# A change to a kernel

A Trainium2 kernel in raw Bass. Each change is traced through the code before it is run; then its result is given, and at the end why.

## The inputs

From the reference program:

~~~python
kernel_name = 'mk_seq_preln_d1_jaxref_r4_1ec1fd'
~~~

The reference program's inputs, by name, type and shape:

~~~text
L0_attn_u: float32 [2, 4096, 256]
L0_attn_W_in: float32 [4640, 256]
L0_attn_conv_w: float32 [4352, 4]
L0_attn_conv_b: float32 [4352]
L0_attn_z_bias: float32 [256]
L0_attn_D: float32 [32]
L0_attn_W_out: float32 [256, 256]
L0_ffn_weight: float32 [256, 256]
L0_ffn_bias: float32 [256]
L0_ffn_delta_w: float32 [256, 8]
L0_ffn_delta_act: float32 [1]
~~~

## The kernel

This version passes the check below. Parts that the changes do not touch are left out, as marked.

~~~python
from contextlib import ExitStack
import concourse.bass as bass
from concourse import mybir
ALU = mybir.AluOpType
ACT = mybir.ActivationFunctionType
F32, F16, BF16, I32 = mybir.dt.float32, mybir.dt.float16, mybir.dt.bfloat16, mybir.dt.int32
AX = mybir.AxisListType
P = 128
D = 256
KT = D // P
NH = 32
HD = D // NH
NS = 64
# ... lines 14 to 16 left out
NSUB = T // P
NP = NH // 2
TAPS = 4
HALO = 4
QUART = NH // 2 // NSUB
# ... lines 22 to 32 left out
CH_B, CH_C, CH_Z, CH_A = D, D + NH * NS, D + 2 * NH * NS, 2 * D + 2 * NH * NS
PARTS = [(0, 0), (0, 1), (1, 0)]
class Steps:
    def __init__(self, sem, names, lead=0):
        self.sem, self.names, self.lead = sem, names.split(), lead
    def after(self, name, turn):
        return (turn + self.lead) * len(self.names) + self.names.index(name) + 1
    def turns(self, n):
        return (n + self.lead) * len(self.names)
class Dmas:
    def __init__(self, sem):
        self.sem = sem
    def done(self, n):
        return n * 16 + 16
def build(nc, u, w_in, conv_w, conv_b, z_bias, d_skip, w_out, f_w, f_b, f_dw, f_da, constf, constb, out):
# ... lines 48 to 54 left out
    with ExitStack() as ctx:
# ... lines 56 to 59 left out
        wpair_d = nc.dram_tensor("wpair_d", [NP + 2, P, 2 * KT * 2 * P], F16).ap()
        par_d = nc.dram_tensor("par_d", [NP + 2, P, 10], F32).ap()
        cs_d = nc.dram_tensor("cs_d", [NBLK, NH, 3, T], BF16).ap()
        ecs_d = nc.dram_tensor("ecs_d", [NBLK, NH, T], F32).ap()
# ... lines 64 to 67 left out
        selh = CF[0:NH, 128:256]
        maskj = CF[0:NH, 256:272]
        csreset = CF[0:NH, 272:272 + P]
# ... lines 71 to 74 left out
        WX = sb("WX", [P, 2, KT, 2, P], F16)
        WZ = sb("WZ", [P, 2, KT, 2, P], F16)
        WA = sb("WA", [P, 2, KT, 2, P], F16)
        PX = sb("PX", [P, 2, 5])
        UZ = sb("UZ", [P, 2])
        UA = sb("UA", [P, 2])
# ... lines 81 to 84 left out
        FBP = sb("FBP", [3, D], BF16)
        UT = [sb(f"UT{e}", [P, KT, 2, HALO + T], F16) for e in range(2)]
        X = [sb(f"X{e}", [P, NSUB, D]) for e in range(2)]
        WDT = [sb(f"WDT{e}", [P, NSUB, NH]) for e in range(2)]
# ... lines 89 to 94 left out
        LNA = [sb("UA_in", [P, D]), sb("XN", [P, D]), sb("STA", [P, 6]), sb("MVA", [P, 2]),
# ... lines 96 to 98 left out
        AB = sb("AB", [NH, 8, P])
        CSP = sb("CSP", [NH, 3, P], BF16)
        DM = sb("DM", [NH, NP, 2])
# ... lines 102 to 128 left out
        WR = [sb(f"WR{e}", [P, 2, D]) for e in range(2)]
        CWR = [sb(f"CWR{e}", [P, 2, 5]) for e in range(2)]
        WS = sb("WS", [P, 4, 2])
        WHL = [sb(f"WHL{e}", [P, 2, KT, 2, P], F16) for e in range(2)]
        WPAR = [sb(f"WPAR{e}", [P, 2, 5]) for e in range(2)]
# ... lines 134 to 139 left out
        FBS = sb("FBS", [1, 3, D], BF16)
# ... lines 141 to 146 left out
        psW = psT[:, D:D + NH]
        psQ = psT[:, D + NH:D + NH + P].bitcast(BF16)
        psN = ps[3][:, 0, 0:P]
        psO = ps[3][:, 0, P:P + D]
        psD0 = ps[3][:, 0, P + D:P + D + NH]
        psU = ps[3][:, 1, 0:D]
        psX = ps[3][:, 1, 0:2 * HX]
        psA = ps[3][0:NH, 1, 2 * HX:2 * HX + P]
        ld_const, ld_fb = sem("ld_const"), sem("ld_fb")
        ld_w = [sem("ld_w0"), sem("ld_w1")]
        ld_u, ld_uc = sem("ld_u"), sem("ld_uc")
        st_w = [Dmas(sem("st_w0")), Dmas(sem("st_w1"))]
# ... lines 159 to 164 left out
        zeroed = sem("zeroed")
        w_dve = Steps(sem("w_dve"), "max floor expo scale undo scaled high low cw par", lead=2)
        w_pe = Steps(sem("w_pe"), "transposed")
        o_dve = Steps(sem("o_dve"), "wout amax floor expo inv step inv2 xs clip bits clamp up q wq wq2 wq3 "
                                    "p1 r1 p2 r2 p3 b1 s1 b2 s2 b3")
# ... lines 170 to 172 left out
        a_dve = Steps(sem("a_dve"), "stats aggr eps norm ut_low x20 x10 x00 x21 x11 x01 "
                                    "relu dt cs tail dm p1 r1 p2 r2 p3 d0", lead=1)
        a_act = Steps(sem("a_act"), "ut_high x30 x31 abs z0 z1 ez lz sig e ln wd ecs x_tok wdt", lead=1)
        a_pe = Steps(sem("a_pe"), "ut x a z x_tok wdt d0", lead=1)
        a_pool = Steps(sem("a_pool"), "rstd xs gate", lead=1)
        f_pe = Steps(sem("f_pe"), "b c", lead=2)
        f_act = Steps(sem("f_act"), "b3 b c3 c", lead=2)
        f_dve = Steps(sem("f_dve"), "b1 b c1 c", lead=2)
        f_pool = Steps(sem("f_pool"), "b xd xw c", lead=2)
        b_pe = Steps(sem("b_pe"), "b_tok n scores0 decay scores", lead=2)
        y_pe = Steps(sem("y_pe"), "y", lead=2)
        b_act = Steps(sem("b_act"), "b_tok l", lead=2)
        y_act = Steps(sem("y_act"), "y", lead=2)
        b_dve = Steps(sem("b_dve"), "carry dat scan sp save m", lead=2)
        c_dve = Steps(sem("c_dve"), "res stats aggr eps norm amax floor expo inv step xs clip bits clamp up q "
                                    "xq out", lead=1)
        c_act = Steps(sem("c_act"), "xqt", lead=1)
# ... lines 190 to 195 stand in the diff
        def run_blocks(engine, quarter, last, start=None):
            def begin(b, p):
                if start is not None:
                    start(b, p)
            begin(1, 1)
            quarter(0, 0, 0, c=False, rest=False, first=True)
            with engine.Fori(1, NSUB) as i:
                quarter(0, i, 0, c=False, rest=False)
            begin(2, 0)
            quarter(1, 0, 1, rest=False)
            with engine.Fori(1, NSUB) as i:
                quarter(1, i, 1)
            if NBLK > 4:
                with engine.Fori(0, (NBLK - 4) // 2) as k:
                    for p in range(2):
                        begin(k * 2 + 3 + p, 1 - p)
                        with engine.Fori(0, NSUB) as i:
                            quarter(k * 2 + 2 + p, i, p)
            begin(NBLK - 1, 1)
            with engine.Fori(0, NSUB) as i:
                quarter(NBLK - 2, i, 0)
            with engine.Fori(0, NSUB) as i:
# ... lines 218 to 220 left out
        def _(sync):
            for dmas in (st_out, st_cs, *st_w, *st_y):
                sync.sem_inc(dmas.sem, dmas.done(0))
# ... lines 224 to 234 left out
            sync.dma_start(FDW[:, :, :], f_dw.rearrange("(k p) c -> p k c", p=P)).then_inc(ld_const, 16)
            sync.dma_start(FDA[:, :], f_da.rearrange("(a b) -> a b", a=1).broadcast_to([P, 1])).then_inc(ld_const, 16)
            sync.dma_start(FB[:, :], f_b.rearrange("(a n) -> a n", a=1)).then_inc(ld_const, 16)
            for e in range(2):
                sync.dma_start(ROWS[e][0:6, :], constb[0:6, 768:768 + T]).then_inc(ld_const, 16)
                sync.dma_start(ROWM[e][6:12, :, :, :].rearrange("r s h l -> r (s h l)"),
                               constb[6:12, 768 + T:768 + 2 * T]).then_inc(ld_const, 16)
            def load_rows(e, base0, base1, turn):
                sync.wait_ge(w_dve.sem, w_dve.turns(turn - 1))
                for tile, rows in enumerate((base0, base1)):
                    sync.dma_start(WR[e][:, tile, :], w_in[rows]).then_inc(ld_w[e], 16)
            def load_conv(e, base0, base1):
                for tile, rows in enumerate((base0, base1)):
                    sync.dma_start(CWR[e][:, tile, 0:4], conv_w[rows]).then_inc(ld_w[e], 16)
                    sync.dma_start(CWR[e][:, tile, 4:5],
# ... lines 250 to 284 stand in the diff
                               wpair_d[s]).then_inc(ld_wp[e], 16)
                sync.wait_ge(f_dve.sem, f_dve.after("c", g - 2))
                sync.dma_start(PAR[e][:, :, :].rearrange("p a b -> p (a b)"), par_d[s]).then_inc(ld_wp[e], 16)
            def load_rows_of(e, g):
                sync.wait_ge(b_pe.sem, b_pe.after("decay", g - 2))
                rows = cs_d.rearrange("n h a t -> (n h) a t")[bass.ds(g * 2, 2)]
                sync.dma_start(ROWS[e][6:12, :], rows.rearrange("h a t -> (h a) t")).then_inc(ld_rows[e], 16)
                for half in range(2):
                    sync.dma_start(ROWM[e][half * 3:half * 3 + 3, :, :, :],
                                   rows.rearrange("h a (s c l) -> c a s h l", s=NSUB, c=2)[half]
                                   ).then_inc(ld_rows[e], 16)
            def store_y(e, g):
                sync.wait_ge(y_act.sem, y_act.after("y", g))
                sync.dma_start(y_d[g], YSB[e][:, :]).then_inc(st_y[e].sem, 16)
            def load_a(t):
                src = u_v[t % (NBLK * NSUB)]
                sync.wait_ge(a_dve.sem, a_dve.after("norm", t - 1))
                sync.dma_start(LNA[0][:, :], src).then_inc(ld_u, 16)
            def store_sums(b, i, t):
                cols = bass.ds(i * P, P)
                sync.wait_ge(a_dve.sem, a_dve.after("p3", t))
                sync.dma_start(cs_d[b][:, :, cols], CSP[:, :, :]).then_inc(st_cs.sem, 16)
                sync.dma_start(ecs_d[b][:, cols], AB[:, 6, :]).then_inc(st_cs.sem, 16)
            def load_c(b, i, t):
                for e in range(2):
                    sync.wait_ge(st_y[e].sem, st_y[e].done(b * (NP // 2) + NP // 2))
# ... lines 311 to 323 left out
            def quarter(b, i, p, a=True, c=True, rest=True, first=False):
                t, j, g = b * NSUB + i, i * QUART, b * NP + i * QUART
                for s in range(QUART):
                    e = s % 2
                    if s == 0:
                        sync.wait_ge(st_cs.sem, st_cs.done((b + 1) * (NSUB * CS_DMAS)))
                    load_rows_of(e, g + s)
                    if s == 1 and a:
                        load_a(t + NSUB + 1)
                    if not (first and s < 2):
                        store_y(e, g + s - 2)
                    if s == 1 and c:
                        load_c(b - 1, i, t - NSUB)
                    load_weights(e, j + s + 2, g + s + 2)
                    if s == 3 and a:
# ... lines 339 to 350 stand in the diff
            run_blocks(sync, quarter, last)
            load_c(NBLK - 1, 0, T_LAST)
            store_c(T_LAST - 1)
            with sync.Fori(1, NSUB) as i:
                load_c(NBLK - 1, i, i + T_LAST)
                store_c(i + (T_LAST - 1))
            store_c(T_LAST + NSUB - 1)
            for e in range(2):
                sync.wait_ge(ld_wp[e], (NG // 2 + 1) * (WP_DMAS * 16))
            sync.wait_ge(st_out.sem, st_out.done(NBLK * NSUB))
        def norm_stats(dve, steps, turn, buffers):
            src, _, st, mv, ve, _ = buffers
            nc.vector.bn_stats(st[:, :], src[:, :]).then_inc(steps.sem, 1)
            dve.wait_ge(steps.sem, steps.after("stats", turn))
            nc.vector.memset(ve[:, :], EPS)
            nc.vector.bn_aggr(mv[:, :], st[:, :]).then_inc(steps.sem, 1)
            dve.wait_ge(steps.sem, steps.after("aggr", turn))
            nc.vector.tensor_tensor(ve[:, :], ve[:, :], mv[:, 1:2], ALU.add).then_inc(steps.sem, 1)
        def norm_apply(dve, steps, turn, buffers, root):
            src, dst, _, mv, _, rstd = buffers
            dve.wait_ge(root.sem, root.after("rstd", turn))
            nc.vector.tensor_scalar(dst[:, :], src[:, :], mv[:, 0:1], rstd[:, :], ALU.subtract, ALU.mult
                                    ).then_inc(steps.sem, 1)
        def quantise(dve, steps, turn, src, n, down, begin=True, end=True):
            def then(ins, name):
                ins.then_inc(steps.sem, 1)
                dve.wait_ge(steps.sem, steps.after(name, turn))
# ... lines 378 to 381 left out
            if begin:
# ... lines 383 to 389 left out
                dve.wait_ge(steps.sem, steps.after("inv", turn))
# ... lines 391 to 393 left out
                else:
                    dve.wait_ge(steps.sem, steps.after("step", turn))
# ... lines 396 to 403 left out
        def conv_taps(dve, steps, turn, tap, par, dst, names):
            for k, name in zip(reversed(range(len(names))), names):
                nc.vector.scalar_tensor_tensor(dst, tap(k), par[:, k:k + 1], dst,
                                               ALU.mult, ALU.add).then_inc(steps.sem, 1)
                if k:
                    dve.wait_ge(steps.sem, steps.after(name, turn))
        def halves(ap):
            return ap.rearrange("p (h t) -> p h t", h=2)
        def pair_tap(ps_tile):
            return lambda k: ps_tile[:, :, k + 1:k + 1 + HT]
        def x_tap(ct):
            return lambda k: psX[:, ct * HX + k + 1:ct * HX + k + 1 + P]
        @blk.vector
        def _(dve):
            v = nc.vector
            for t in (*UT, SST, D0, *WR):
                v.memset(t[:], 0.0)
            for t in (*XD, *XW, SP[0]):
                v.memset(t[:], 0.0)
            v.memset(SP[1][:], 0.0).then_inc(zeroed, 1)
            dve.sem_inc(w_dve.sem, w_dve.turns(0))
            dve.sem_inc(c_dve.sem, c_dve.turns(0))
            def prepare(e, turn, loads, dst, undo, par):
                def then(ins, name):
                    ins.then_inc(w_dve.sem, 1)
                    dve.wait_ge(w_dve.sem, w_dve.after(name, turn))
                dve.wait_ge(ld_w[e], loads)
                amax, rs = WS[:, 0, :], WS[:, 1, :]
                then(v.tensor_reduce(amax, WR[e][:, :, :], AX.X, ALU.max, apply_absolute_value=True), "max")
                then(v.tensor_scalar(amax, amax, TINY, None, ALU.max), "floor")
                then(v.tensor_scalar(amax.bitcast(I32), amax.bitcast(I32), EXPONENT, None, ALU.bitwise_and), "expo")
                then(v.tensor_scalar(rs.bitcast(I32), amax.bitcast(I32), -1.0, float((254 + W_EXP) << 23),
                                     ALU.mult, ALU.add), "scale")
                then(v.tensor_scalar(undo.bitcast(I32), amax.bitcast(I32), float(-((W_EXP + 10) << 23)), None,
                                     ALU.add), "undo")
                then(v.tensor_tensor(QX[:, 0:512].rearrange("p (a b) -> p a b", a=2), WR[e][:, :, :],
                                     rs.unsqueeze(2).broadcast_to([P, 2, D]), ALU.mult), "scaled")
                dve.wait_ge(w_pe.sem, w_pe.after("transposed", turn))
                t = ps[0][:, 0, :].rearrange("p (t k m) -> p t k m", t=2, k=KT)
                then(v.tensor_copy(dst[:, :, :, 0, :], t), "high")
                then(v.tensor_tensor(dst[:, :, :, 1, :], t, dst[:, :, :, 0, :], ALU.subtract), "low")
                if par is None:
                    dve.sem_inc(w_dve.sem, 2)
                else:
                    v.tensor_tensor(par[:, :, 0:4], CWR[e][:, :, 0:4], undo.unsqueeze(2).broadcast_to([P, 2, 4]),
# ... lines 449 to 462 stand in the diff
            dve.wait_ge(ld_const, N_CONST * 16)
            dve.wait_ge(o_pe.sem, o_pe.after("wout", 0))
            v.tensor_copy(WOT[:, :, :], ps[1][:, 0, :].rearrange("p (a b) -> p a b", a=2)).then_inc(o_dve.sem, 1)
            dve.wait_ge(o_act.sem, o_act.after("up", 0))
            quantise(dve, o_dve, 0, FW[:, :], 2 * NQB, FS[:, 2, 0:2 * NQB])
            wq = QX[:, 0:512].rearrange("p (n q) -> p n q", q=QB)
            then(v.tensor_tensor(wq, wq, QE[:, 2, 0:2 * NQB].unsqueeze(2).broadcast_to([P, 2 * NQB, QB]),
                                 ALU.mult), "wq")
            then(v.tensor_tensor(wq, wq, FS[:, 1, 0:2 * NQB].unsqueeze(2).broadcast_to([P, 2 * NQB, QB]),
                                 ALU.mult), "wq2")
            then(v.tensor_scalar(QX[:, 0:512], QX[:, 0:512], FS[:, 1, 2 * NQB:2 * NQB + 1], None, ALU.mult), "wq3")
            dve.wait_ge(o_pe.sem, o_pe.after("wq", 0))
            t = ps[2][:, 0, :].rearrange("p (a b) -> p a b", a=2)
            r = QM[:, 0:512].rearrange("p (a b) -> p a b", a=2)
            then(v.tensor_copy(WQT[:, :, 0, :], t), "p1")
            then(v.tensor_tensor(r, t, WQT[:, :, 0, :], ALU.subtract), "r1")
            then(v.tensor_copy(WQT[:, :, 1, :], r), "p2")
            then(v.tensor_tensor(r, r, WQT[:, :, 1, :], ALU.subtract), "r2")
            then(v.tensor_copy(WQT[:, :, 2, :], r), "p3")
            then(v.tensor_copy(FBS[:, 0, :], FB[:, :]), "b1")
            then(v.tensor_tensor(FBR[:, 0, :], FB[:, :], FBS[:, 0, :], ALU.subtract), "s1")
# ... lines 484 to 489 stand in the diff
            def conv_b(e, g):
                dve.wait_ge(f_pool.sem, f_pool.after("b", g))
                conv_taps(dve, f_dve, g, pair_tap(psB), PAR[e][:, 0, :], halves(BC[e][:, 0, :]), ("b1", "b"))
            def conv_c(e, g):
                dve.wait_ge(f_pool.sem, f_pool.after("c", g))
                conv_taps(dve, f_dve, g, pair_tap(psC), PAR[e][:, 1, :], halves(BC[e][:, 1, :]), ("c1", "c"))
            def back(e, slot, d_slot, g):
                def after(name):
                    dve.wait_ge(b_dve.sem, b_dve.after(name, g))
                v.tensor_scalar(DAT[:, :, 0], SST[:, slot, :], keep[:, at(g)], None, ALU.mult).then_inc(b_dve.sem, 1)
                dve.wait_ge(b_pe.sem, b_pe.after("n", g))
                for h in range(2):
                    n_t = psN[h * NS:(h + 1) * NS, :].rearrange("n (c h p) -> n h c p", h=2, p=HD)
                    i = v.tensor_copy(DAT[h * NS:(h + 1) * NS, :, 1:NC + 1].rearrange("n p c -> n c p"), n_t[:, h])
                i.then_inc(b_dve.sem, 1)
                after("dat")
# ... lines 506 to 519 left out
            def halo(b, p):
                dve.wait_ge(a_dve.sem, a_dve.after("ut_low", b * NSUB - 1))
# ... lines 522 to 524 left out
            def a_then(t):
                def then(ins, name):
                    ins.then_inc(a_dve.sem, 1)
                    dve.wait_ge(a_dve.sem, a_dve.after(name, t))
                return then
            def a_stats(t):
                dve.wait_ge(ld_u, t * 16 + 16)
                norm_stats(dve, a_dve, t, LNA)
            def a_low(p, i, t):
                dve.wait_ge(a_pe.sem, a_pe.after("ut", t))
                dve.wait_ge(a_act.sem, a_act.after("ut_high", t))
                cols = bass.ds(i * P + HALO, P)
                v.scalar_tensor_tensor(UT[p][:, :, 1, cols], psU.rearrange("p (k t) -> p k t", k=KT), U_SCALE,
                                       UT[p][:, :, 0, cols], ALU.mult, ALU.subtract).then_inc(a_dve.sem, 1)
            def a_conv(t, ct):
                dve.wait_ge(a_act.sem, a_act.after("abs", t))
                conv_taps(dve, a_dve, t, x_tap(ct), PX[:, ct, :], XT[:, ct, :],
                          (f"x2{ct}", f"x1{ct}", f"x0{ct}"))
            def a_sums(t):
                then = a_then(t)
                dve.wait_ge(a_pe.sem, a_pe.after("a", t))
                dve.wait_ge(a_act.sem, a_act.after("ln", t))
                then(v.tensor_scalar(AB[:, 0, :], psA, UA[0:NH, 0:1], 0.0, ALU.mult, ALU.max), "relu")
                then(v.scalar_tensor_tensor(AB[:, 4, :], AB[:, 0, :], -1.0, AB[:, 3, :],
                                            ALU.mult, ALU.subtract), "dt")
                then(v.tensor_tensor_scan(AB[:, 5, :], csreset, AB[:, 4, :], 0.0, ALU.mult, ALU.add), "cs")
                cs = AB[:, 5, :].rearrange("h (c l) -> h c l", l=Q)
                v.tensor_tensor(AB[:, 7, :].rearrange("h (c l) -> h c l", l=Q),
                                cs[:, :, Q - 1:Q].broadcast_to([NH, 2, Q]), cs,
                                ALU.subtract).then_inc(a_dve.sem, 1)
            def a_parts(t):
                then = a_then(t)
                dve.wait_ge(st_cs.sem, st_cs.done(t * CS_DMAS))
                then(v.tensor_copy(CSP[:, 0, :], AB[:, 5, :]), "p1")
                then(v.tensor_tensor(AB[:, 2, :], AB[:, 5, :], CSP[:, 0, :], ALU.subtract), "r1")
                then(v.tensor_copy(CSP[:, 1, :], AB[:, 2, :]), "p2")
                then(v.tensor_tensor(AB[:, 3, :], AB[:, 2, :], CSP[:, 1, :], ALU.subtract), "r2")
                v.tensor_copy(CSP[:, 2, :], AB[:, 3, :]).then_inc(a_dve.sem, 1)
            def a_chunks(t):
                dve.wait_ge(a_act.sem, a_act.after("ecs", t))
                ends = AB[:, 6, :].rearrange("h (a c l) -> h a c l", a=1, l=Q)[:, :, :, Q - 1]
                v.tensor_tensor(DM[:, :, :], ends.broadcast_to([NH, NP, 2]),
                                maskj.unsqueeze(2).broadcast_to([NH, NP, 2]), ALU.mult
                                ).then_inc(a_dve.sem, 1)
            def a_d0(p, i, t):
                dve.wait_ge(a_pe.sem, a_pe.after("d0", t))
                d = psD0.rearrange("n (j a c) -> n j a c", a=1, c=2)
                chunks = bass.ds(i * 2 + 1, 2)
                if p:
                    v.tensor_scalar(D0[:, 0:1, :, chunks], d[:, NP - 1:NP].broadcast_to([P, 1, HD, 2]),
                                    1.0, None, ALU.mult)
                    i = v.tensor_scalar(D0[:, NP + 1:2 * NP, :, chunks], d[:, 0:NP - 1].broadcast_to([P, NP - 1, HD, 2]),
                                        1.0, None, ALU.mult)
                else:
                    i = v.tensor_scalar(D0[:, 1:NP + 1, :, chunks], d.broadcast_to([P, NP, HD, 2]),
                                        1.0, None, ALU.mult)
                i.then_inc(a_dve.sem, 1)
# ... lines 582 to 587 left out
            def c_scale(t):
                norm_apply(dve, c_dve, t, LNC, c_pool)
# ... lines 590 to 597 left out
            def c_out(t):
                dve.wait_ge(c_pe.sem, c_pe.after("ffn", t))
                dve.wait_ge(st_out.sem, st_out.done(t))
                v.tensor_tensor(OUT[:, :], psO, LNC[0][:, :], ALU.add).then_inc(c_dve.sem, 1)
            def quarter(b, i, p, a=True, c=True, rest=True, first=False):
                t, j, g = b * NSUB + i, i * QUART, b * NP + i * QUART
                ta, tc, tr = t + NSUB, t - NSUB, t - NSUB - 1
                for s in range(QUART):
                    e = s % 2
                    conv_b(e, g + s)
                    if s == 3 and a:
                        a_chunks(ta)
                    if s == 0 and a:
                        a_stats(ta)
                    if s == 1 and a:
                        a_low(1 - p, i, ta)
# ... lines 614 to 619 left out
                    if s == 2 and a:
                        a_conv(ta, 1)
                    if s == 3 and a:
                        a_parts(ta)
                    if s == 0 and a:
                        norm_apply(dve, a_dve, ta, LNA, a_pool)
                    if s == 0 and rest:
                        c_res(tr)
                    conv_c(e, g + s)
                    if s == 2 and a:
                        a_sums(ta)
                    if s == 1 and a:
                        a_conv(ta, 0)
                    if s == 3 and rest:
                        c_out(tr)
# ... lines 635 to 649 stand in the diff
                c_res(t)
                c_scale(t)
                c_round(t)
                c_out(t)
        @blk.gpsimd
        def _(pool):
            g_ = nc.gpsimd
            pool.wait_ge(ld_const, N_CONST * 16)
            g_.memset(POW[:], -0.5).then_inc(zeroed, 1)
            pool.sem_inc(f_pool.sem, f_pool.turns(0))
            pool.sem_inc(a_pool.sem, a_pool.turns(0))
            pool.sem_inc(c_pool.sem, c_pool.turns(0))
            def add_tap(e, tile, g):
                name = "bc"[tile]
                pool.wait_ge(f_act.sem, f_act.after(name, g))
                g_.tensor_tensor(BC[e][:, tile, :], BC[e][:, tile, :], TAP[tile][:, :], ALU.add
                                 ).then_inc(f_pool.sem, 1)
            def operands(e, p, j, g):
                pool.wait_ge(y_pe.sem, y_pe.after("y", g - 2))
                for half in range(2):
                    rows = slice(half * Q, (half + 1) * Q)
# ... lines 671 to 674 left out
                for half in range(2):
                    rows = slice(half * Q, (half + 1) * Q)
# ... lines 677 to 684 left out
            def a_gate(p, i, t):
                cols = bass.ds(i * P, P)
                pool.wait_ge(a_dve.sem, a_dve.after("x01", t))
                pool.wait_ge(a_act.sem, a_act.after("sig", t))
                g_.tensor_tensor(SPARE[:, :], POW[:, :], POW[:, :], ALU.add)
                g_.tensor_tensor(XS[p][:, :, cols], XT[:, :, :], DSK[:, :].unsqueeze(2).broadcast_to([P, 2, P]),
                                 ALU.mult).then_inc(a_pool.sem, 1)
                g_.tensor_tensor(GZ[p][:, :, cols], ZT[:, 0, :, :], ZT[:, 1, :, :], ALU.mult
                                 ).then_inc(a_pool.sem, 1)
# ... lines 694 to 709 left out
            def quarter(b, i, p, a=True, c=True, rest=True, first=False):
                t, j, g = b * NSUB + i, i * QUART, b * NP + i * QUART
                ta, tc, tr = t + NSUB, t - NSUB, t - NSUB - 1
                for s in range(QUART):
# ... lines 714 to 722 left out
                    if s == 0 and a:
                        root(a_dve, LNA, a_pool, ta)
# ... lines 725 to 733 left out
            with pool.Fori(0, NSUB) as i:
                root(a_dve, LNA, a_pool, i)
                a_gate(0, i, i)
            run_blocks(pool, quarter, lambda: None)
            with pool.Fori(0, NSUB) as i:
# ... lines 739 to 744 left out
        def _(act):
# ... lines 746 to 753 left out
            act.sem_inc(a_act.sem, a_act.turns(0))
            act.sem_inc(f_act.sem, f_act.turns(0))
            act.sem_inc(b_act.sem, b_act.turns(0))
            act.sem_inc(y_act.sem, y_act.turns(0))
            act.sem_inc(c_act.sem, c_act.turns(0))
            def conv_begin(tap, par, dst):
                return a_.activation(dst, tap(3), ACT.Identity, bias=par[:, 4:5], scale=par[:, 3:4])
# ... lines 761 to 775 left out
            def outputs(e, h, g):
                act.wait_ge(y_pe.sem, y_pe.after("y", g))
                act.wait_ge(st_y[e].sem, st_y[e].done(h))
# ... lines 779 to 783 left out
            def a_begin(t):
                act.wait_ge(a_pool.sem, a_pool.after("gate", t - 1))
                act.wait_ge(a_pe.sem, a_pe.after("a", t))
                for ct in range(2):
                    conv_begin(x_tap(ct), PX[:, ct, :], XT[:, ct, :]).then_inc(a_act.sem, 1)
                a_.activation(AB[:, 1, :], psA, ACT.Abs, scale=UA[0:NH, 0:1]).then_inc(a_act.sem, 1)
                act.wait_ge(a_pe.sem, a_pe.after("z", t))
                for ct in range(2):
                    a_.activation(ZT[:, 0, ct, :], psZ[:, ct * P:(ct + 1) * P], ACT.Identity, bias=ZB[:, ct:ct + 1],
                                  scale=UZ[:, ct:ct + 1]).then_inc(a_act.sem, 1)
# ... lines 794 to 803 left out
            def a_decays(t):
                act.wait_ge(a_dve.sem, a_dve.after("tail", t))
                a_.activation(AB[:, 1, :], AB[:, 7, :], ACT.Exp).then_inc(a_act.sem, 1)
                act.wait_ge(st_cs.sem, st_cs.done(t * CS_DMAS))
                a_.activation(AB[:, 6, :], AB[:, 5, :], ACT.Exp).then_inc(a_act.sem, 1)
            def a_tokens(p, i, t):
                act.wait_ge(a_pe.sem, a_pe.after("wdt", t))
                a_.activation(X[p][:, bass.ds(i, 1), :], psZ.unsqueeze(1), ACT.Copy).then_inc(a_act.sem, 1)
                a_.activation(WDT[p][:, bass.ds(i, 1), :], psW.unsqueeze(1), ACT.Copy).then_inc(a_act.sem, 1)
# ... lines 813 to 815 left out
            def quarter(b, i, p, a=True, c=True, rest=True, first=False):
                t, g, h = b * NSUB + i, b * NP + i * QUART, b * (NP // 2) + i * (QUART // 2)
                ta, tc, tr = t + NSUB, t - NSUB, t - NSUB - 1
                for s in range(QUART):
# ... lines 820 to 836 left out
                    if s == 3 and a:
                        a_tokens(1 - p, i, ta)
                    if s == 2 and rest:
                        c_tokens(tr)
            with act.Fori(0, NSUB) as i:
# ... lines 842 to 845 left out
                a_tokens(0, i, i)
# ... lines 847 to 852 left out
            with act.Fori(0, NSUB + 1) as i:
                c_tokens(i + (T_LAST - 1))
        @blk.tensor
        def _(pe):
            mm = nc.tensor.matmul
            pe.wait_ge(ld_const, N_CONST * 16)
            def transpose(dst, src, idt=None):
                k = src.shape[0]
                return nc.tensor.transpose(dst, src, (ident if idt is None else idt)[0:k, 0:k])
            def transpose_rows(turn):
                pe.wait_ge(w_dve.sem, w_dve.after("scaled", turn))
                for tile in range(2):
                    for k in range(KT):
                        o = (tile * KT + k) * P
                        i = transpose(ps[0][:, 0, o:o + P], QX[:, o:o + P])
                i.then_inc(w_pe.sem, 1)
            for k in range(KT):
# ... lines 870 to 879 stand in the diff
                    i = transpose(ps[2][:, 0, k * D + ot * P:k * D + (ot + 1) * P],
                                  QX[:, ot * D + k * P:ot * D + (k + 1) * P])
            i.then_inc(o_pe.sem, 1)
            pe.sem_inc(f_pe.sem, f_pe.turns(0))
            pe.sem_inc(b_pe.sem, b_pe.turns(0))
# ... lines 885 to 890 stand in the diff
                n = 0
                for k in range(KT):
                    for wp, up in PARTS:
                        i = mm(dst, w[:, k, wp, :], utp[:, k, up, cols], start=n == 0, stop=n == KT * len(PARTS) - 1)
                        n += 1
                return i
            def project(ps_tile, w, p, middle=None):
                for half in range(2):
                    if half and middle is not None:
                        middle()
                    i = products(ps_tile[:, half, 0:HALO + HT], w, UT[p], slice(half * HT, half * HT + HALO + HT))
                return i
            def project_b(e, p, h, g):
                pe.wait_ge(ld_wp[e], (h + 1) * (WP_DMAS * 16))
                pe.wait_ge(f_dve.sem, f_dve.after("b", g - 1))
# ... lines 906 to 956 left out
            def a_transpose(t):
                pe.wait_ge(a_dve.sem, a_dve.after("norm", t))
                for k in range(KT):
                    i = transpose(psU[:, k * P:(k + 1) * P], LNA[1][:, k * P:(k + 1) * P])
                i.then_inc(a_pe.sem, 1)
            def a_project(p, i, t, g):
                pe.wait_ge(a_act.sem, a_act.after("ut_high", t))
                pe.wait_ge(a_dve.sem, a_dve.after("ut_low", t))
                for ct in range(2):
                    x = products(psX[:, ct * HX:(ct + 1) * HX], WX[:, ct], UT[p], bass.ds(i * P, HX))
                x.then_inc(a_pe.sem, 1)
                products(psA, WA[:, 0, :, :, 0:NH], UT[p], bass.ds(i * P + HALO, P)).then_inc(a_pe.sem, 1)
                if g is None:
                    pe.wait_ge(a_act.sem, a_act.after("wdt", t - 1))
                else:
                    pe.wait_ge(b_act.sem, b_act.after("l", g))
                for ct in range(2):
                    x = products(psZ[:, ct * P:(ct + 1) * P], WZ[:, ct], UT[p], bass.ds(i * P + HALO, P))
                x.then_inc(a_pe.sem, 1)
            def a_tokens(t):
                pe.wait_ge(a_dve.sem, a_dve.after("x01", t))
                pe.wait_ge(a_act.sem, a_act.after("wd", t))
                for ct in range(2):
                    i = transpose(psZ[:, ct * P:(ct + 1) * P], XT[:, ct, :])
                i.then_inc(a_pe.sem, 1)
                transpose(psW, AB[:, 1, :]).then_inc(a_pe.sem, 1)
            def a_chunks(t):
                pe.wait_ge(a_dve.sem, a_dve.after("dm", t))
                mm(psD0, selh, DM[:, :, :].rearrange("h j c -> h (j c)"), start=True, stop=True
                   ).then_inc(a_pe.sem, 1)
# ... lines 987 to 998 left out
            def c_linear(t):
                pe.wait_ge(c_act.sem, c_act.after("xqt", t))
                mm(psO, onesb, FBP[:, :], start=True, stop=False)
# ... lines 1002 to 1008 left out
            def quarter(b, i, p, a=True, c=True, rest=True, first=False):
                t, g, h = b * NSUB + i, b * NP + i * QUART, b * (NP // 2) + i * (QUART // 2)
# ... lines 1011 to 1013 left out
                def freed_n0():
                    pe.wait_ge(a_dve.sem, a_dve.after("d0", ta - 1 if a else NBLK * NSUB - 1))
# ... lines 1016 to 1024 left out
                def late1():
                    if a:
                        a_project(1 - p, i, ta, g)
# ... lines 1028 to 1037 left out
                def late3():
                    pe.wait_ge(b_act.sem, b_act.after("l", g + 2))
                    pe.wait_ge(b_dve.sem, b_dve.after("dat", g + 2))
                    if a:
                        a_tokens(ta)
                        a_chunks(ta)
# ... lines 1044 to 1048 left out
                for s in range(QUART):
# ... lines 1050 to 1057 left out
                        freed_n[s]()
                        states(1 - e, g + s - 1)
                    if s == 1 and a:
                        a_transpose(ta)
                    project_c(e, p, g + s)
                    if not (first and s == 0):
                        scores_and_decays(1 - e, hs - 1 + e, g + s - 1)
                    late[s]()
            def last():
                pe.wait_ge(c_dve.sem, c_dve.after("out", T_LAST - 2))
                outputs(0, NG - 2)
                pe.wait_ge(f_dve.sem, f_dve.after("c", NG - 1))
                pe.wait_ge(y_act.sem, y_act.after("y", NG - 2))
                tokens(1, NG - 1)
                states(1, NG - 1)
# ... lines 1073 to 1082 stand in the diff
                c_project(t)
                c_transpose(t)
                c_linear(t)
_INS = ["L0_attn_u", "L0_attn_W_in", "L0_attn_conv_w", "L0_attn_conv_b", "L0_attn_z_bias", "L0_attn_D",
        "L0_attn_W_out", "L0_ffn_weight", "L0_ffn_bias", "L0_ffn_delta_w", "L0_ffn_delta_act"]
def constants(n_batch, length):
    import numpy as np
    n_pairs = n_batch * (length // T) * NP
    cf = np.zeros((P, 272 + P + n_pairs), np.float32)
    cf[:, 0:128] = np.eye(P)
    head = np.arange(NH)[:, None]
    cf[0:NH, 128:256] = head % 2 == np.arange(P)[None, :] // NS
    cf[0:NH, 256:272] = head // 2 == np.arange(NP)[None, :]
    cf[0:NH, 272:272 + P] = np.arange(P) % Q != 0
    cf[:, 272 + P:] = np.arange(n_pairs) // NP % (length // T) != 0
# ... lines 1098 to 1128 left out
~~~

## The check

Each version is built for the chip and then run in the instruction-level simulator with its race detector on. The run must end, and the outputs must be finite and agree with the reference within bounds. A version can fail by a data race, a semaphore race, a deadlock, NaN or inf, wrong values, a read of memory that it has not written, or a refusal by the build. The simulator fills memory that was never written with NaN and refuses most reads of bytes that still belong to an earlier tile. The race detector takes semaphore waits and drains, with what follows from them, as order. Queue order serves between TensorE's matmuls and transposes, except in the row-tile case below; on another engine it does not order a compute instruction's write after an earlier compute instruction's read, whatever the distance. It also counts as data races, when nothing orders them, two engines on one PSUM bank and 32-partition quadrant, reads included; two matmuls from different row tiles of one tiling mode into one bank and quadrant; and two Pool instructions in which different Q7 cores both read or both write the same 16 partitions, the cores being counted from each operand's start partition. A wait on an engine's compute instruction covers its earlier compute instructions. Most reads of SBUF or PSUM bytes last written under another tensor's name are refused, padding included.

## Change 1, to the kernel above

~~~diff
--- before.py
+++ after.py
@@ -190,6 +190,7 @@
         c_pe = Steps(sem("c_pe"), "proj xqt ffn", lead=1)
         c_pool = Steps(sem("c_pool"), "yo yd yx gate rstd", lead=1)
         blk = ctx.enter_context(nc.Block())
+        W_PAIRS = 3
         N_CONST = 2 + 1 + 2 + 5 + 4
         def at(i):
             return bass.ds(i, 1)
@@ -250,35 +251,13 @@
                                    conv_b[rows].rearrange("(p a) -> p a", a=1)).then_inc(ld_w[e], 16)
             def load_pair(e, j):
                 b_rows, c_rows = bass.ds(j * P + CH_B, P), bass.ds(j * P + CH_C, P)
-                load_rows(e, b_rows, c_rows, j)
-                load_conv(e, b_rows, c_rows)
+                load_rows(1 - e, b_rows, c_rows, j + W_PAIRS)
+                load_conv(1 - e, b_rows, c_rows)
             def store_pair(e, j):
-                sync.wait_ge(w_dve.sem, w_dve.after("par", j))
+                sync.wait_ge(w_dve.sem, w_dve.after("par", j + W_PAIRS))
                 sync.dma_start(wpair_d[j], WHL[e][:, :, :, :, :].rearrange("p t k a m -> p (t k a m)")
                                ).then_inc(st_w[e].sem, 16)
                 sync.dma_start(par_d[j], WPAR[e][:, :, :].rearrange("p a b -> p (a b)")).then_inc(st_w[e].sem, 16)
-            sync.wait_ge(zeroed, 2)
-            load_pair(0, 0)
-            load_pair(1, 1)
-            with sync.Fori(0, NP // 2 - 1) as k:
-                for e in range(2):
-                    store_pair(e, k * 2 + e)
-                    load_pair(e, k * 2 + e + 2)
-            store_pair(0, NP - 2)
-            load_rows(0, slice(0, P), slice(P, 2 * P), NP)
-            load_conv(0, slice(0, P), slice(P, 2 * P))
-            store_pair(1, NP - 1)
-            load_rows(1, slice(CH_Z, CH_Z + P), slice(CH_Z + P, CH_Z + 2 * P), NP + 1)
-            sync.wait_ge(w_dve.sem, w_dve.turns(NP + 1))
-            sync.dma_start(WR[0][0:NH, 0, :], w_in[CH_A:CH_A + NH]).then_inc(ld_w[0], 16)
-            sync.wait_ge(o_dve.sem, o_dve.after("b3", 0))
-            for i in range(3):
-                sync.dma_start(FBP[i:i + 1, :], FBS[:, i, :]).then_inc(ld_fb, 16)
-            for e in range(2):
-                sync.wait_ge(st_w[e].sem, st_w[e].done(NP))
-            sync.dma_start(wpair_d[NP:NP + 2], wpair_d[0:2]).then_inc(st_w[0].sem, 16)
-            sync.dma_start(par_d[NP:NP + 2], par_d[0:2]).then_inc(st_w[0].sem, 16)
-            sync.wait_ge(st_w[0].sem, st_w[0].done(NP + 2))
             def load_weights(e, s, g):
                 sync.wait_ge(f_pe.sem, f_pe.after("c", g - 2))
                 sync.dma_start(WP[e][:, :, :, :, :].rearrange("p t k a m -> p (t k a m)"),
@@ -339,12 +318,37 @@
                         store_sums(b + 1, i, t + NSUB)
                     if s == 3 and rest:
                         store_c(t - NSUB - 1)
+            sync.wait_ge(zeroed, 2)
+            load_rows(0, slice(0, P), slice(P, 2 * P), 0)
+            load_conv(0, slice(0, P), slice(P, 2 * P))
+            load_rows(1, slice(CH_Z, CH_Z + P), slice(CH_Z + P, CH_Z + 2 * P), 1)
+            load_a(0)
+            sync.wait_ge(o_dve.sem, o_dve.after("b3", 0))
+            for i in range(3):
+                sync.dma_start(FBP[i:i + 1, :], FBS[:, i, :]).then_inc(ld_fb, 16)
+            sync.wait_ge(w_dve.sem, w_dve.turns(1))
+            sync.dma_start(WR[0][0:NH, 0, :], w_in[CH_A:CH_A + NH]).then_inc(ld_w[0], 16)
+            load_pair(0, 0)
+            load_pair(1, 1)
+            def prepare_quarter(i, more):
+                for s in range(QUART):
+                    store_pair(s % 2, i * QUART + s)
+                    if more or s < QUART - 2:
+                        load_pair(s % 2, i * QUART + s + 2)
+                    if s == 1:
+                        load_a(i + 1)
+                    if s == 3:
+                        store_sums(0, i, i)
+            with sync.Fori(0, NSUB - 1) as i:
+                prepare_quarter(i, True)
+            prepare_quarter(NSUB - 1, False)
+            for e in range(2):
+                sync.wait_ge(st_w[e].sem, st_w[e].done(NP))
+            sync.dma_start(wpair_d[NP:NP + 2], wpair_d[0:2]).then_inc(st_w[0].sem, 16)
+            sync.dma_start(par_d[NP:NP + 2], par_d[0:2]).then_inc(st_w[0].sem, 16)
+            sync.wait_ge(st_w[0].sem, st_w[0].done(NP + 2))
             for e in range(2):
                 load_weights(e, e, e)
-            load_a(0)
-            with sync.Fori(0, NSUB) as i:
-                load_a(i + 1)
-                store_sums(0, i, i)
             def last():
                 store_y(0, NG - 2)
                 store_y(1, NG - 1)
@@ -449,14 +453,6 @@
                                     ALU.mult).then_inc(w_dve.sem, 1)
                     v.tensor_copy(par[:, :, 4], CWR[e][:, :, 4]).then_inc(w_dve.sem, 1)
             dve.wait_ge(zeroed, 2)
-            with dve.Fori(0, NP // 2) as k:
-                for e in range(2):
-                    j = k * 2 + e
-                    dve.wait_ge(st_w[e].sem, st_w[e].done(k * 2))
-                    prepare(e, j, k * 96 + 96, WHL[e], WS[:, 2, :], WPAR[e])
-            prepare(0, NP, NP * 48 + 96, WX, WS[:, 2, :], PX)
-            prepare(1, NP + 1, NP * 48 + 32, WZ, UZ[:, :], None)
-            prepare(0, NP + 2, NP * 48 + 96 + 16, WA, UA[:, :], None)
             def then(ins, name):
                 ins.then_inc(o_dve.sem, 1)
                 dve.wait_ge(o_dve.sem, o_dve.after(name, 0))
@@ -484,6 +480,9 @@
             then(v.tensor_copy(FBS[:, 1, :], FBR[:, 0, :]), "b2")
             then(v.tensor_tensor(FBR[:, 1, :], FBR[:, 0, :], FBS[:, 1, :], ALU.subtract), "s2")
             v.tensor_copy(FBS[:, 2, :], FBR[:, 1, :]).then_inc(o_dve.sem, 1)
+            prepare(0, 0, 96, WX, WS[:, 2, :], PX)
+            prepare(1, 1, 32, WZ, UZ[:, :], None)
+            prepare(0, 2, 96 + 16, WA, UA[:, :], None)
             dve.sem_inc(a_dve.sem, a_dve.turns(0))
             dve.sem_inc(f_dve.sem, f_dve.turns(0))
             dve.sem_inc(b_dve.sem, b_dve.turns(0))
@@ -635,15 +634,26 @@
                     if s == 3 and a:
                         a_d0(1 - p, i, ta)
             with dve.Fori(0, NSUB) as i:
-                a_stats(i)
-                norm_apply(dve, a_dve, i, LNA, a_pool)
-                a_low(0, i, i)
-                a_conv(i, 0)
-                a_conv(i, 1)
-                a_sums(i)
-                a_chunks(i)
-                a_parts(i)
-                a_d0(0, i, i)
+                for s in range(QUART):
+                    e, j = s % 2, i * QUART + s
+                    k = i * (QUART // 2) + s // 2
+                    if s == 1:
+                        norm_apply(dve, a_dve, i, LNA, a_pool)
+                    if s == 3:
+                        a_sums(i)
+                    dve.wait_ge(st_w[e].sem, st_w[e].done(k * 2))
+                    prepare(1 - e, j + W_PAIRS, k * 96 + (96 + 32 if e == 0 else 96 + 112), WHL[e], WS[:, 2, :], WPAR[e])
+                    if s == 0:
+                        a_stats(i)
+                    if s == 1:
+                        a_low(0, i, i)
+                    if s == 2:
+                        a_conv(i, 0)
+                        a_conv(i, 1)
+                    if s == 3:
+                        a_chunks(i)
+                        a_parts(i)
+                        a_d0(0, i, i)
             run_blocks(dve, quarter, lambda: back(1, 0, 0, NG - 1), halo)
             with dve.Fori(0, NSUB + 1) as i:
                 t = i + (T_LAST - 1)
@@ -870,10 +880,6 @@
                 for ct in range(2):
                     i = transpose(ps[1][:, 0, ct * D + k * P:ct * D + (k + 1) * P], WO[:, k, ct * P:(ct + 1) * P])
             i.then_inc(o_pe.sem, 1)
-            with pe.Fori(0, NP) as j:
-                transpose_rows(j)
-            for turn in range(NP, NP + 3):
-                transpose_rows(turn)
             pe.wait_ge(o_dve.sem, o_dve.after("wq3", 0))
             for ot in range(2):
                 for k in range(KT):
@@ -885,6 +891,8 @@
             pe.sem_inc(y_pe.sem, y_pe.turns(0))
             pe.sem_inc(a_pe.sem, a_pe.turns(0))
             pe.sem_inc(c_pe.sem, c_pe.turns(0))
+            for turn in range(W_PAIRS):
+                transpose_rows(turn)
             pe.wait_ge(ld_fb, 48)
             pe.wait_ge(o_dve.sem, o_dve.after("b3", 0))
             def products(dst, w, utp, cols):
@@ -1073,10 +1081,15 @@
                 scores_and_decays(1, NG // 2 - 1, NG - 1)
                 outputs(1, NG - 1)
             with pe.Fori(0, NSUB) as i:
-                a_transpose(i)
-                a_project(0, i, i, None)
-                a_tokens(i)
-                a_chunks(i)
+                for s in range(QUART):
+                    transpose_rows(i * QUART + (s + W_PAIRS))
+                    if s == 1:
+                        a_transpose(i)
+                    if s == 2:
+                        a_project(0, i, i, None)
+                    if s == 3:
+                        a_tokens(i)
+                        a_chunks(i)
             run_blocks(pe, quarter, last)
             with pe.Fori(0, NSUB + 1) as i:
                 t = i + (T_LAST - 1)
~~~

### Trace

1. Hunks in order.
 - Setup: adds `W_PAIRS = 3`.
 - Sync, first: `load_pair` and `store_pair` shift to turn `j + 3`, and loads go to `WR[1 - e]`/`CWR[1 - e]`. The old load and store sequence is removed.
 - Sync, second: a new sequence stands just before `last`: X rows (turn 0), Z rows (turn 1), `load_a(0)`, the FBP loads, A rows, pairs 0 and 1, then `prepare_quarter` with `load_a(i + 1)` and `store_sums`. Its DMAs raise `ld_w`, `ld_u`, `ld_fb`, `st_w`, `st_cs`.
 - DVE: the preparing loop before the FFN-weight work goes away. Three `prepare` calls (WX, WZ, WA) come after "b3" and before `dve.sem_inc(a_dve.sem, ...)`.
 - DVE prologue: the phase-A steps are mixed with `prepare` for the pairs. QX, WS, WHL and WPAR are touched.
 - PE: `transpose_rows` for the three first turns moves behind the wq transposes, and the rest move into the prologue loop. Bank 0 of `ps[0]` and QX are touched.

2. Load counts on `ld_w`. Turn 0 issues two row DMAs and four conv DMAs into buffer 0, giving 96, and `prepare(0, 0, 96, ...)` asks for 96. Turn 1 issues two row DMAs into buffer 1, giving 32, as asked. The A rows add 16 to buffer 0, giving 112, and `96 + 16` is asked. Pair 0 lands in buffer 1: 32 + 96 = 128, against `96 + 32` more than `k * 96` at k = 0. Pair 1 lands in buffer 0: 112 + 96 = 208, against `96 + 112`. For k = 1 and for the last k = 7 each side grows by 96 per k. The counts agree.

3. Reuse of WR. `load_rows` waits for `w_dve.turns(turn - 1)`, with ten names and lead 2. For pair 0, turn 3, that is (2 + 2) * 10 = 40, which is the end of turn 1, the last reader of `WR[1]`. For pair 1, turn 4, it is 50, the end of turn 2, the last reader of `WR[0]`. The A load waits for `turns(1)` = 30, the end of turn 0. These close by the quoted waits, and the two skipped increments for WZ and WA are made up by `dve.sem_inc(w_dve.sem, 2)`.

4. Reuse of WHL. The wait is `st_w[e].done(k * 2)` = 32k + 16. The initial increment is 16 and each stored pair adds 32, so after k stores the value is exactly that. Closed for k = 0 (16), 1 (48) and 7 (240).

5. QX across the moved blocks: could `prepare(0, 0, ...)` overwrite QX while PE still transposes wq? DVE passes `dve.wait_ge(o_pe.sem, o_pe.after("wq", 0))` before "p1", and the `prepare` calls come later in its program. The wq transposes are thereby finished. Closed.

6. Start-up order on the sync queue. Which waits does it meet, in program order?
 - `sync.wait_ge(zeroed, 2)`: DVE's memsets and Pool's POW memset raise it.
 - `load_rows(0, ..., 0)` waits for `w_dve` ≥ 10, and `load_rows(1, ..., 1)` for 20. DVE raises it by 20 early, through `dve.sem_inc(w_dve.sem, w_dve.turns(0))`.
 - `load_a(0)` executes `sync.wait_ge(a_dve.sem, a_dve.after("norm", t - 1))` with t = 0. That is `after("norm", -1)` = (-1 + 1) * 21 + 3 + 1 = 4, since "norm" has index 3 and the lead is 1. So sync stops until `a_dve` ≥ 4.
 - Only behind this stand the FBP loads, the wait `w_dve.turns(1)` and the A-row DMA into `WR[0]`.

7. Who raises `a_dve` to 4? The printed initial raise is `dve.sem_inc(a_dve.sem, a_dve.turns(0))` on DVE, worth 21. All other printed increments of `a_dve` are on phase-A instructions that come after it in DVE's program. In the new program this raise stands directly after
 `prepare(0, 0, 96, WX, ...)`, `prepare(1, 1, 32, WZ, ...)`, `prepare(0, 2, 96 + 16, WA, ...)`.
 So the raise is behind the third `prepare`.

8. What does the third `prepare` need? It begins with `dve.wait_ge(ld_w[e], loads)`, here `ld_w[0]` ≥ 112. Before sync reaches `load_a(0)`, `ld_w[0]` has been given 6 * 16 = 96. The missing 16 come from `sync.dma_start(WR[0][0:NH, 0, :], w_in[CH_A:CH_A + NH]).then_inc(ld_w[0], 16)`, which stands after `load_a(0)` on sync. No other issuer of `ld_w[0]` is printed.

9. Hand run.
 - Sync issues turn 0 and turn 1, then waits for `a_dve` ≥ 4 with the value 0.
 - DVE does wout, the quantising, "b1" to "b3", then turn 0 (`ld_w[0]` = 96 suffices), with PE serving `transpose_rows(0)`. It does turn 1 with `ld_w[1]` = 32 and `transpose_rows(1)`.
 - DVE then waits for `ld_w[0]` ≥ 112, with the value 96.
 - PE waits in `transpose_rows(2)` for "scaled" of turn 2.
 - Sync waits for DVE, and DVE waits for sync.
 The cycle does not depend on timing. In the kernel above it could not form, because `load_a(0)` came after every weight load and store, and DVE needed nothing further from sync before its raise.

10. Could a left-out line break the cycle? Lines 224 to 234 on sync and 378 to 403 on DVE are not printed. A raise of `a_dve` by another engine would contradict the one-writer scheme of `Steps`, in which each of these semaphores is raised at the start by its own engine (`pool.sem_inc(a_pool...)`, `act.sem_inc(a_act...)`). Nothing printed shows one.

11. Remaining prologue, briefly: would it run if it were reached?
 - At s = 1 DVE applies the norm, then prepares turn 4i + 4. PE transposes that turn, then runs `a_transpose`.
 - At s = 2 DVE prepares turn 4i + 5 before `a_conv`, and PE does that turn before `a_project`.
 - At s = 3 `a_sums` waits for PE's "a" from s = 2, then comes turn 4i + 6, then `a_chunks`, which meets PE's `a_tokens` and `a_chunks`.
 - On sync, `load_a(i + 1)` at s = 1 waits for norm i, and `store_sums` at s = 3 waits for "p3". Before that, `load_pair(1, 4i + 5)` waits for the end of turn 4i + 6, which DVE reaches before "p3".
 The orders agree, so no second cycle appears.

12. Any data race before the stop? In the moved `prepare` turns up to there DVE, PE and sync share, among others, QX, `ps[0]`, WR and CWR, guarded by "scaled", "transposed" and `ld_w`. The new names are all defined before use, and no operand has a new form.

13. Weighing: the cycle of steps 6 to 9 is certain on every schedule and met in start-up, before any phase-A instruction runs. Sync stands at `load_a(0)` for the lead increment of `a_dve`, which DVE gives only after `prepare(0, 2, ...)`, whose rows sync has yet to load. The forecast is a deadlock.

Verdict before the run: it deadlocks (chance of passing: 3 in 100).

### Result

The version deadlocked.

~~~text
DeadlockException: Deadlock detected!
simulate(): machine quiescent with 20 timeline(s) still parked — deadlock:
  core 0 I-15268: parked on SemWait { wait: SyncWait { sync_type: semaphore, id: 126, ant_name: Some("a_pe"), wait_mode: sem_ge_reg, wait_value: None, wait_reg: Some("Activation_tmp_7861") }, receive_overhead_ns: 4 }
  core 0 I-2434: parked on SemWait { wait: SyncWait { sync_type: semaphore, id: 102, ant_name: Some("ld_w0"), wait_mode: sem_ge_imm, wait_value: Some(112), wait_reg: None }, receive_overhead_ns: 7 }
  core 0 I-6030: parked on SemWait { wait: SyncWait { sync_type: semaphore, id: 124, ant_name: Some("a_dve"), wait_mode: sem_ge_reg, wait_value: None, wait_reg: Some("Pool_tmp_6027") }, receive_overhead_ns: 35 }
  core 0 I-84: parked on SemWait { wait: SyncWait { sync_type: semaphore, id: 124, ant_name: Some("a_dve"), wait_mode: sem_ge_imm, wait_value: Some(4), wait_reg: None }, receive_overhead_ns: 0 }
[cut]
~~~

## Trying a fix

Steps 6 to 9 already found this fault. The parked wait on `a_dve` for 4 is sync at `load_a(0)`; the one on `ld_w0` for 112 is the third `prepare`, whose last 16 stand behind that call. The `a_pe` and `a_dve` register waits on Activation and Pool are likely followers; the message is cut. With DVE's raise left behind the third `prepare`, `load_a(0)` must follow the A-row load. Placed after `load_pair(1, 1)`, which already waits for the end of turn 2, it holds up no weight load.

~~~diff
--- before.py
+++ after.py
@@ -323,5 +323,4 @@
             load_conv(0, slice(0, P), slice(P, 2 * P))
             load_rows(1, slice(CH_Z, CH_Z + P), slice(CH_Z + P, CH_Z + 2 * P), 1)
-            load_a(0)
             sync.wait_ge(o_dve.sem, o_dve.after("b3", 0))
             for i in range(3):
@@ -331,4 +330,5 @@
             load_pair(0, 0)
             load_pair(1, 1)
+            load_a(0)
             def prepare_quarter(i, more):
                 for s in range(QUART):
~~~

Sync now loads the A rows before it waits for `a_dve`, so turn 2 can end and the raise of 21 follows. DVE first needs `ld_u` after turn 3, whose rows pair 0 has brought. All `ld_w` counts stay as traced. Later, `project_b` writes a bank only after `ld_wp`, which follows every "par". The remaining risk is a fault hidden by the early stop, chiefly an unprinted PSUM or buffer alias now live beside `prepare`. Chance of passing: 83 in 100.

The patched version passed the check.

The pass confirms the cure: sync now reaches the A-row DMA without needing `a_dve`. The patched version was not run on a chip. The forecast's "the raise of 21 follows" is false: `a_dve` has 22 names, so `turns(0)` is 22. The move keeps the rest of the change, and with DVE's raise left behind turn 2 it gives up no early load: `load_a(0)` could then not be issued during the first three turns. Directly behind the A-row DMA would be another place by the code, untested.

## Why change 1 failed

The rule comes from the code: sync and DVE each run their program in order, so a wait may not stand ahead of work that the waited-for engine needs before it gives the increment.

In the kernel before the change, every load on `ld_w` preceded `load_a(0)`, which protected these lines.

A chip would hang as well (not run): the Trainium skill's page on debugging hangs names unsatisfiable semaphore waits as a cause of hangs.

The trace in hindsight. The forecast was right, and steps 6 to 9 decided it by setting sync's order against DVE's.

Step 6 is false in "(-1 + 1) * 21": `a_dve` has 22 names, 11 in each string. The product is zero, so the wait value 4 stands. Step 7 is false in "worth 21": `turns(0)` is 22. Step 8's "No other issuer of `ld_w[0]` is printed" is too wide: `load_pair(1, 1)` raises it too, since it loads into buffer `1 - e`, but it also stands behind `load_a(0)` on sync. Step 9's "every weight load and store" is too wide, since the `load_weights` calls in `quarter` come after `load_a(0)`, but DVE's raise waits on none of them. Step 10 counts lines 382, 390, 394 and 395 as not printed, though they are; none of them raises `a_dve`.

The other counts hold: 96, 32, 112, 128 and 208 on `ld_w`; 40, 50 and 30 on `w_dve`; 32k + 16 on `st_w`.

Step 10 rested on left-out lines and on the one-writer pattern. The message settles it, since `a_dve` never reached 4. Step 11's reading that the prologue orders agree fits the patched version, which passed with the interleaved prologue and only moved `load_a(0)`. The trace named no second fault, and the run showed none.

To carry over. When a wait is moved earlier on a queue, check that the increment it needs, an initial raise included, does not depend, directly or through another engine, on anything the same queue issues after that wait.
